# A change to a kernel

A Trainium2 kernel in raw Bass. Each change is traced through the code before it is run; then its result is given, and at the end why.

## The inputs

From the reference program:

~~~python
kernel_name = 'mk_adj_preln_d1_adj_r2_ff9b28'
_drawn_inputs = setup_inputs
def setup_inputs(seed: int=0):
    np.random.seed(seed)
    _w = jnp.asarray
    def _rec_inputs():
        import jax
        import jax.numpy as jnp
        _gk = jax.random.key(seed)
        x = -0.0005963 + 1.001 * jax.random.normal(jax.random.fold_in(_gk, 1), (2048, 256), jnp.float32)
        _w = (1.0 + jnp.arange(2048, dtype=jnp.float32)) ** (-0.5)
        _w = _w / _w.mean()
        _pij = jnp.clip(0.0078125 * _w[:, None] * _w[None, :], 0.0, 1.0)
        _a = jax.random.uniform(jax.random.fold_in(_gk, 2), (2048, 2048)) < _pij
        _af = _a.astype(jnp.float32)
        adj = _af
        return (x, adj)
    x, adj = _rec_inputs()
    def _L0_gnn_setup():
        import jax, jax.numpy as jnp
        import numpy as np
        N = 3072
        D_IN = 256
        D_OUT = 256
        DENSITY = 0.005
        key = jax.random.key(seed)
        ks = jax.random.split(key, 12)
        x = jax.random.normal(ks[0], (N, D_IN), dtype=jnp.float32)
        adj_a = (jax.random.uniform(ks[1], (N, N)) < DENSITY).astype(jnp.float32)
        adj_b = (jax.random.uniform(ks[2], (N, N)) < DENSITY).astype(jnp.float32)
        W_sa = jax.random.normal(ks[3], (D_IN, D_OUT), dtype=jnp.float32) * (1.414 / np.sqrt(D_IN + D_OUT))
        a_sa = jax.random.normal(ks[4], (1, 2 * D_OUT), dtype=jnp.float32) * (1.414 / np.sqrt(1 + 2 * D_OUT))
        stdv = 1.0 / np.sqrt(D_OUT)
        W_gcnb = jax.random.uniform(ks[5], (D_IN, D_OUT), minval=-stdv, maxval=stdv, dtype=jnp.float32)
        b_gcnb = jax.random.uniform(ks[6], (D_OUT,), minval=-stdv, maxval=stdv, dtype=jnp.float32)
        s = 1.0 / np.sqrt(2 * D_IN)
        Wa = jax.random.uniform(ks[7], (1, 2 * D_IN), minval=-s, maxval=s, dtype=jnp.float32)
        ba = jax.random.uniform(ks[8], (1,), minval=-s, maxval=s, dtype=jnp.float32)
        Wb = jax.random.uniform(ks[9], (1, 2 * D_IN), minval=-s, maxval=s, dtype=jnp.float32)
        bb = jax.random.uniform(ks[10], (1,), minval=-s, maxval=s, dtype=jnp.float32)
        return {'x': x, 'adj_a': adj_a, 'adj_b': adj_b, 'W_sa': W_sa, 'a_sa': a_sa, 'W_gcnb': W_gcnb, 'b_gcnb': b_gcnb, 'Wa': Wa, 'ba': ba, 'Wb': Wb, 'bb': bb}
    _L0_gnn_all = _L0_gnn_setup()
    _L0_gnn_in = {k: v for k, v in _L0_gnn_all.items() if k in ('W_sa', 'a_sa', 'W_gcnb', 'b_gcnb', 'Wa', 'ba', 'Wb', 'bb')}
    del _L0_gnn_all
    return {'x': x, 'adj': adj, 'L0_gnn_W_sa': _L0_gnn_in['W_sa'], 'L0_gnn_a_sa': _L0_gnn_in['a_sa'], 'L0_gnn_W_gcnb': _L0_gnn_in['W_gcnb'], 'L0_gnn_b_gcnb': _L0_gnn_in['b_gcnb'], 'L0_gnn_Wa': _L0_gnn_in['Wa'], 'L0_gnn_ba': _L0_gnn_in['ba'], 'L0_gnn_Wb': _L0_gnn_in['Wb'], 'L0_gnn_bb': _L0_gnn_in['bb']}
def setup_inputs(seed=0):
    import zlib
    import numpy as np
    out = dict(_drawn_inputs(seed))
    spreads = {}
    factors = {'L0_gnn_W_sa': 2.942, 'L0_gnn_a_sa': 8.0, 'L0_gnn_b_gcnb': 23.426, 'L0_gnn_Wa': 4.262}
    for name, (base, spread) in spreads.items():
        noise = np.random.default_rng([zlib.crc32(name.encode()), seed]).standard_normal(out[name].shape)
        drawn = base * np.exp(spread * noise) if base else spread * noise
        out[name] = jnp.asarray(drawn.astype(out[name].dtype))
    for name, factor in factors.items():
        out[name] = (out[name] * factor).astype(out[name].dtype)
    return out
~~~

## The kernel

This version passes the check below. Parts that the changes do not touch are left out, as marked.

~~~python
from contextlib import ExitStack
import math
import concourse.bass as bass
from concourse import mybir
F32 = mybir.dt.float32
F16 = mybir.dt.float16
ALU = mybir.AluOpType
ACT = mybir.ActivationFunctionType
P = 128
N = 2048
D = 256
NT = N // P
KT = D // P
GT = 4
NG = NT // GT
CW = 512
NC = N // CW
# ... lines 18 to 20 left out
ZRING = 3
LAG = 2
ESLOT = 12
ADJ = 3
AGG = 3
BANK = 512
H_SCALE = 2.0 ** 8
W_SCALE = 2.0 ** 5
PROD = H_SCALE * W_SCALE
MV_SCALE = 2.0 ** 4
E_SCALE = 2.0 ** 15
FAR = 60000.0
LN_EPS = 1e-5
SUM_EPS = 1e-5
SLOPE = 0.01
SL, SR, CA, CB = range(4)
# ... lines 37 to 64 stand in the diff
        var_s = sb("var_s", [P, NT], F32)
        neg_mean = sb("neg_mean", [P, NT], F32)
        rstd = sb("rstd", [P, NT], F32)
        shift = sb("shift", [P, NT], F32)
        nat_hi = sb("nat_hi", [P, NT, D], F16)
        nat_lo = sb("nat_lo", [P, NT, D], F16)
# ... lines 71 to 77 stand in the diff
        eps_col = sb("eps_col", [P, NT], F32)
        gate_c = sb("gate_c", [P, NT, 2], F32)
        sl_row = sb("sl_row", [P, N], F32)
# ... lines 81 to 92 stand in the diff
        gate_t = sb("gate_t", [P, 2, 2, 2], F32)
        gate_b = sb("gate_b", [P, 2, 2], F32)
        den = sb("den", [P, 2, 2], F32)
        rden = sb("rden", [P, 2, 2], F32)
        weight_a = sb("weight_a", [P, 2, 2], F32)
        part_b = sb("part_b", [P, 2, D], F32)
# ... lines 99 to 115 stand in the diff
        rstd_ready = sem("rstd_ready")
        norm_ready = sem("norm_ready")
        h0_done = sem("h0_done")
        nat_high = sem("nat_high")
        nat_ready = sem("nat_ready")
        turned = sem("turned")
        h0t_high = sem("h0t_high")
        h0t_ready = sem("h0t_ready")
        wide_product = sem("wide_product")
        exs_ready = sem("exs_ready")
        factors_done = sem("factors_done")
        scales_ready = sem("scales_ready")
        mv_high = sem("mv_high")
        mv_ready = sem("mv_ready")
        column_done = sem("column_done")
        column_high = sem("column_high")
        narrow_ready = sem("narrow_ready")
        sl_turned = sem("sl_turned")
        sl_ready = sem("sl_ready")
# ... lines 135 to 145 left out
        gate_arg = sem("gate_arg")
        b_read = sem("b_read")
        gate_tanh = sem("gate_tanh")
        gate_b_done = sem("gate_b_done")
        b_gated = sem("b_gated")
        a_done = sem("a_done")
        den_done = sem("den_done")
        rden_done = sem("rden_done")
        weight_done = sem("weight_done")
        a_read = sem("a_read")
        tanh_done = sem("tanh_done")
        res_ready = sem("res_ready")
        wt_sb = c_sb[:, C_WT:C_END].rearrange("p (k d) -> p k d", k=KT)
        wl_bank = ps[:, 7, 0:2 * KT].rearrange("p (k n) -> p k n", k=KT)
        last_halves = (slice(D // 2, D), slice(0, D // 2))
        last_banks = (3, 1)
# ... lines 162 to 169 stand in the diff
            sp.wait_ge(res_ready, NPAIR)
            sp.dma_start(out[:, NT - 2, :], res[:, 1, 0, :]).then_inc(res_free[1], 16)
            for k, cols in enumerate(last_halves):
                sp.wait_ge(res_ready, NPAIR + 1 + k)
                sp.dma_start(out[:, NT - 1, cols], res[:, 1, 1, cols]).then_inc(res_free[1], 16)
            sp.wait_ge(res_free[0], 16 * (NPAIR // 2))
            sp.wait_ge(res_free[1], 16 * (NPAIR // 2 + 2))
        @block.gpsimd
        def _(pool):
# ... lines 179 to 224 stand in the diff
            load_adj(7)
# ... lines 226 to 264 stand in the diff
                    act.wait_ge(post_product, 2 * (c - AGG) + 2)
                bank = B_BANKS[c]
                act.activation(agg_hi[:, c % AGG, :, :], ps[:, bank:bank + 2, :], ACT.Copy, scale=1.0 / H_SCALE)\
                    .then_inc(agg_high, 1)
            def act_exp(n):
                act.wait_ge(z_done, n + 1)
                act.activation(z[:, n % ZRING, :, :], z[:, n % ZRING, :, :], ACT.Exp, bias=log_e[:, 0:1],
                               scale=SLOPE - 1.0).then_inc(exp_done, 1)
# ... lines 273 to 285 stand in the diff
                if p >= 2:
                    act.wait_ge(weight_done, p - 1)
                act.activation(gate_t[:, p % 2, :, :], gate_in[:, p % 2, :, :], ACT.Tanh, scale=0.5).then_inc(gate_tanh, 1)
            def gated(p):
                act.wait_ge(b_read, p + 1)
                act.wait_ge(gate_b_done, p + 1)
                if p >= 2:
                    act.wait_ge(a_read, p - 1)
                for q in range(2):
                    ins = act.activation(gated_b[:, p % 2, q, :], part_b[:, q, :], ACT.Copy, scale=gate_b[:, p % 2, q:q + 1])
                ins.then_inc(b_gated, 1)
# ... lines 297 to 339 stand in the diff
                    agg_highs(1)
                    half_added(3)
                if n == 10:
                    agg_highs(2)
                    gates(0)
                if n == 11:
                    gated(0)
                if n == 13:
                    gates(1)
                if n == 14:
                    gated(1)
                    squashed(0, 0)
                if n == 16:
                    squashed(1, 1)
                if n == 19:
                    agg_highs(3)
# ... lines 356 to 364 left out
                if 4 * p + 10 >= NE:
                    gates(p)
                if 4 * p + 11 >= NE:
                    gated(p)
                if 4 * p + 14 >= NE:
                    squashed(p, p)
            gates(6)
            gated(6)
            squashed(6, 6)
            gates(7)
            gated(7)
            squashed(7, 7, slice(0, 1))
            for k, cols in enumerate(last_halves):
# ... lines 378 to 421 stand in the diff
                dve.wait_ge(agg_high, c + 1)
                bank = B_BANKS[c]
                dve.scalar_tensor_tensor(out=agg_lo[:, c % AGG, :, :], in0=ps[:, bank:bank + 2, :], scalar=1.0 / H_SCALE,
                                         in1=agg_hi[:, c % AGG, :, :], op0=ALU.mult, op1=ALU.subtract).then_inc(agg_ready, 1)
            def dve_far(n):
                c, j = n // JP, 2 * (n % JP)
                dve.wait_ge(adj_landed[piece_of(c, j)], 16)
                if n >= 2:
                    dve.wait_ge(z_done, n - 1)
                dve.tensor_scalar(far[:, n % 2, :, :], adj16[:, c % ADJ, j:j + 2, :], -FAR, FAR, ALU.mult, ALU.add)\
                    .then_inc(far_ready, 1)
            def dve_z(n):
                c, j = n // JP, 2 * (n % JP)
                if j == 0:
                    dve.wait_ge(sl_ready, c + 1)
                if n >= ZRING:
                    dve.wait_ge(e_ready, n - ZRING + 1)
                dve.wait_ge(far_ready, n + 1)
                for u in range(2):
                    ins = dve.scalar_tensor_tensor(out=z[:, n % ZRING, u, :], in0=sl_row[:, c * CW:(c + 1) * CW],
                                                   scalar=exs[:, j + u, SR:SR + 1], in1=far[:, n % 2, u, :],
                                                   op0=ALU.add, op1=ALU.max)
                ins.then_inc(z_done, 1)
            def dve_low(n):
                dve.wait_ge(e_high, n + 1)
                s = 2 * (n % ESLOT)
                dve.tensor_tensor(e_lo[:, s:s + 2, :], z[:, n % ZRING, :, :], e_hi[:, s:s + 2, :], ALU.subtract)\
                    .then_inc(e_ready, 1)
            def b_parts(p):
                dve.wait_ge(post_product, p + 1)
                if p == 0:
                    dve.wait_ge(narrow_ready, 2)
                if p >= 2:
                    dve.wait_ge(gate_tanh, p - 1)
                dve.scalar_tensor_tensor(out=gate_in[:, p % 2, :, :], in0=ps[:, 6:8, D:D + 2], scalar=1.0 / W_SCALE,
# ... lines 457 to 463 stand in the diff
                dve.wait_ge(gate_tanh, p + 1)
                if p >= 2:
                    dve.wait_ge(b_gated, p - 1)
                dve.tensor_scalar(gate_b[:, p % 2, :], gate_t[:, p % 2, :, 1], 1.0, None, ALU.add).then_inc(gate_b_done, 1)
            def a_weights(p, n, done, q=slice(0, 2)):
                s = p % 2
                ts = slice(2 * p + q.start, 2 * p + q.stop)
                banks = slice(2 * s + q.start, 2 * s + q.stop)
                dve.wait_ge(a_done, done)
                dve.tensor_tensor(den[:, s, q], ps[:, banks, D], eps_col[:, ts], ALU.add).then_inc(den_done, 1)
                dve.wait_ge(den_done, n + 1)
                dve.reciprocal(rden[:, s, q], den[:, s, q]).then_inc(rden_done, 1)
                dve.wait_ge(rden_done, n + 1)
                dve.scalar_tensor_tensor(out=weight_a[:, s, q], in0=gate_t[:, s, q, 0], scalar=1.0, in1=rden[:, s, q],
                                         op0=ALU.add, op1=ALU.mult).then_inc(weight_done, 1)
            def logits(p, n, q=range(2)):
# ... lines 480 to 484 left out
                for qq in q:
                    ins = dve.scalar_tensor_tensor(out=logit[:, s, qq, :], in0=ps[:, 2 * s + qq, 0:D],
                                                   scalar=weight_a[:, s, qq:qq + 1], in1=gated_b[:, s, qq, :],
                                                   op0=ALU.mult, op1=ALU.add)
                ins.then_inc(a_read, 1)
            def results(p, n, q=slice(0, 2), cols=slice(0, D)):
                s = p % 2
                dve.wait_ge(tanh_done, n + 1)
                if p >= 2:
                    dve.wait_ge(res_free[s], 16 * (p // 2))
                if p == 0:
                    dve.wait_ge(xh_ready, NG)
                ts = slice(2 * p + q.start, 2 * p + q.stop)
                dve.scalar_tensor_tensor(out=res[:, s, q, cols], in0=logit[:, s, q, cols], scalar=0.5, in1=x_sb[:, ts, cols],
                                         op0=ALU.mult, op1=ALU.add).then_inc(res_ready, 1)
            def a_side(p):
                a_weights(p, p, p + 1)
# ... lines 502 to 530 stand in the diff
                    dve_far(n + 1)
                dve_z(n)
                if n >= LAG:
                    dve_low(n - LAG)
                if n == 2:
                    agg_lows(0)
                if n == 7:
                    agg_lows(1)
                if n == 10:
                    b_parts(0)
                    agg_lows(2)
                if n == 11:
                    b_gates(0)
# ... lines 544 to 580 left out
            b_gates(7)
            a_weights(7, 7, 8, slice(0, 1))
            logits(7, 7, range(1))
            results(7, 7, slice(0, 1))
            a_weights(7, 8, 9, slice(1, 2))
            for k, cols in enumerate(last_halves):
                dve.wait_ge(weight_done, 9)
                dve.wait_ge(a_done, 9 + k)
                dve.scalar_tensor_tensor(out=logit[:, 1, 1, cols], in0=ps[:, last_banks[k], cols],
                                         scalar=weight_a[:, 1, 1:2], in1=gated_b[:, 1, 1, cols],
                                         op0=ALU.mult, op1=ALU.add).then_inc(a_read, 1)
                results(7, 8 + k, slice(1, 2), cols)
        @block.tensor
# ... lines 594 to 632 stand in the diff
                    pe.wait_ge(mv_ready, NT)
                if j0 == 0 and c >= 2:
# ... lines 635 to 642 stand in the diff
                                            adj16[:, c % ADJ, j, :], start=(j == 0 and h == 0), stop=(j == NT - 1 and h == 1))
                if j1 == NT:
                    ins.then_inc(b_done, 1)
# ... lines 646 to 652 stand in the diff
                    pe.wait_ge(agg_ready, c + 1)
# ... lines 654 to 660 stand in the diff
                s = (2 * (c * JP + j // 2)) % (2 * ESLOT) + j % 2
                i1 = slice(tile * P, (tile + 1) * P)
                pe.matmul(ps[:, bank, cols], e_hi[:, s, i1], mv_lo[:, j, cols], start=(j == 0), stop=False)
                pe.matmul(ps[:, bank, cols], e_hi[:, s, i1], mv_hi[:, j, cols], start=False, stop=False)
                return pe.matmul(ps[:, bank, cols], e_lo[:, s, i1], mv_hi[:, j, cols], start=False, stop=(j == NT - 1))
            def a_pair(p):
                c, pr = p // 2, p % 2
                if p == 0:
                    pe.wait_ge(sl_ready, NG)
                    pe.wait_ge(narrow_ready, 1)
                    pe.wait_ge(mv_ready, NT)
                if p >= 2:
                    pe.wait_ge(a_read, p - 1)
                for j in range(NT):
                    if j % 2 == 0 and pr == 0:
                        pe.wait_ge(e_ready, c * JP + j // 2 + 1)
                    for q in range(2):
                        ins = a_products(2 * (p % 2) + q, c, j, 2 * pr + q)
                    if j == NT - 1:
                        ins.then_inc(a_done, 1)
                    elif j % 2 == 1 and pr == 1:
                        ins.then_inc(e_used, 1)
                    if j == NT // 2:
                        post(p)
            def last_pair():
                p, c = NPAIR - 1, NC - 1
                pe.wait_ge(a_read, p - 1)
                for j in range(NT):
                    ins = a_products(2, c, j, 2)
                    if j == NT // 2:
                        post(p)
                ins.then_inc(a_done, 1)
                for k, cols in enumerate(last_halves):
                    if k == 1:
                        pe.wait_ge(a_read, p)
                    width = D // 2 + (1 if k == 0 else 0)
# ... lines 697 to 702 stand in the diff
                    ins = pe.matmul(wl_bank[:, k, :], wt_sb[:, m, k * P:(k + 1) * P],
                                    c_sb[:, C_AVEC + 2 * m:C_AVEC + 2 * m + 2], start=(m == 0), stop=(m == KT - 1))
# ... lines 705 to 726 stand in the diff
            b_products(3, 0, 16)
            for p in range(2, NPAIR - 1):
                a_pair(p)
            last_pair()
def kernel(x, adj, L0_gnn_W_sa, L0_gnn_a_sa, L0_gnn_W_gcnb, L0_gnn_b_gcnb, L0_gnn_Wa, L0_gnn_ba, L0_gnn_Wb, L0_gnn_bb):
    import numpy as np
    import concourse.bacc as bacc
    from concourse.bass_utils import run_bass_kernel_spmd
    x, adj, w_sa, a_sa, w_g, b_g, w_a, b_a, w_b, b_b = (np.asarray(a) for a in (
        x, adj, L0_gnn_W_sa, L0_gnn_a_sa, L0_gnn_W_gcnb, L0_gnn_b_gcnb, L0_gnn_Wa, L0_gnn_ba, L0_gnn_Wb, L0_gnn_bb))
# ... lines 737 to 750 stand in the diff
    out = nc.dram_tensor("out", (P, NT, D), F32, kind="ExternalOutput").ap()
    build(nc, *args, out)
    got = run_bass_kernel_spmd(nc, [arrays], core_ids=[0])
    return np.asarray(got.results[0]["out"]).transpose(1, 0, 2).reshape(N, D)
~~~

## The check

Each version is built for the chip and then run in the instruction-level simulator with its race detector on. The run must end, and the outputs must be finite and agree with the reference within bounds. A version can fail by a data race, a semaphore race, a deadlock, NaN or inf, wrong values, a read of memory that it has not written, or a refusal by the build. The simulator fills memory that was never written with NaN and refuses most reads of bytes that still belong to an earlier tile. The race detector takes semaphore waits and drains, with what follows from them, as order. Queue order serves between TensorE's matmuls and transposes, except in the row-tile case below; on another engine it does not order a compute instruction's write after an earlier compute instruction's read, whatever the distance. It also counts as data races, when nothing orders them, two engines on one PSUM bank and 32-partition quadrant, reads included; two matmuls from different row tiles of one tiling mode into one bank and quadrant; and two Pool instructions in which different Q7 cores both read or both write the same 16 partitions, the cores being counted from each operand's start partition. A wait on an engine's compute instruction covers its earlier compute instructions. Most reads of SBUF or PSUM bytes last written under another tensor's name are refused, padding included.

## Change 1, to the kernel above

~~~diff
--- before.py
+++ after.py
@@ -37,28 +37,39 @@
 NX = 4
 WA = D + NX
 WG = D + 2
-C_AVEC, C_BAB, C_BIAS = 0, 4, 6
-C_WT = C_BIAS + D
+C_AVEC, C_WT = 0, 4
 C_END = C_WT + KT * D
-WIDE_BANKS = (2, 3, 6, 7)
+R_BAB, R_BIAS = 0, 2
+R_END = R_BIAS + D
+NU = NT // 2
+WARM = 16
+X_PARTS = ((0, 2), (2, 4), (4, 8), (8, 12), (12, 16))
+WIDE_BANKS = (2, 6)
 B_BANKS = (4, 6, 4, 4)
 ADJ_PIECES = ((0, 0, 4), (0, 4, 8), (0, 8, 16), (1, 0, 8), (1, 8, 16), (2, 0, 8), (2, 8, 16), (3, 0, 8), (3, 8, 16))
+def x_part(u):
+    return next(i for i, (lo, hi) in enumerate(X_PARTS) if lo <= 2 * u < hi)
 def piece_of(c, j):
     return next(i for i, (pc, lo, hi) in enumerate(ADJ_PIECES) if pc == c and lo <= j < hi)
-def build(nc, x, adj_t, weights, consts, out):
+def build(nc, x, adj_t, w_wide, w_post, consts, rows, out):
     with ExitStack() as ctx:
         def sb(name, shape, dt):
             return ctx.enter_context(nc.sbuf_tensor(name, shape, dt))
         def sem(name):
             return ctx.enter_context(nc.semaphore(name))
         ps = ctx.enter_context(nc.psum_tensor("ps", [P, 8, BANK], F32))
-        w_sb = sb("w_sb", [P, KT, WA + WG], F32)
+        wa_sb = sb("wa_sb", [P, KT, WA], F32)
+        wg_sb = sb("wg_sb", [P, KT, WG], F32)
         c_sb = sb("c_sb", [P, C_END], F32)
-        w_hi = sb("w_hi", [P, KT, WA + WG], F16)
-        w_lo = sb("w_lo", [P, KT, WA + WG], F16)
+        r_sb = sb("r_sb", [P, R_END], F32)
+        wa_hi = sb("wa_hi", [P, KT, WA], F16)
+        wa_lo = sb("wa_lo", [P, KT, WA], F16)
+        wg_hi = sb("wg_hi", [P, KT, WG], F16)
+        wg_lo = sb("wg_lo", [P, KT, WG], F16)
         ident = sb("ident", [P, P], F32)
         log_e = sb("log_e", [P, 1], F32)
-        power = sb("power", [P, GT], F32)
+        log_s = sb("log_s", [P, 1], F32)
+        power = sb("power", [P, 2], F32)
         x_sb = sb("x_sb", [P, NT, D], F32)
         stats = sb("stats", [P, NT, 6], F32)
         mean_var = sb("mean_var", [P, NT, 2], F32)
@@ -71,7 +82,6 @@
         mv_hi = sb("mv_hi", [P, NT, D + 2], F16)
         mv_lo = sb("mv_lo", [P, NT, D + 2], F16)
         exs = sb("exs", [P, NT, NX], F32)
-        factor_r = sb("factor_r", [P, NT], F32)
         factor_l = sb("factor_l", [P, NT], F32)
         scale_a = sb("scale_a", [P, NT], F32)
         column = sb("column", [P, NT], F32)
@@ -81,12 +91,11 @@
         adj16 = sb("adj16", [P, ADJ, NT, CW], F16)
         e_hi = sb("e_hi", [P, 2 * ESLOT, CW], F16)
         e_lo = sb("e_lo", [P, 2 * ESLOT, CW], F16)
-        scratch = sb("scratch", [P, 4096], F32)
-        h0 = scratch[:, 0:2048].rearrange("p (s t d) -> p s t d", s=2, t=GT)
-        h0t_hi = scratch[:, 2048:3072].bitcast(F16).rearrange("p (s k n) -> p s k n", s=2, k=KT)
-        h0t_lo = scratch[:, 3072:4096].bitcast(F16).rearrange("p (s k n) -> p s k n", s=2, k=KT)
-        z = scratch[:, 0:ZRING * 2 * CW].rearrange("p (s u n) -> p s u n", s=ZRING, u=2)
-        far = scratch[:, ZRING * 2 * CW:4096].bitcast(F16).rearrange("p (s u n) -> p s u n", s=2, u=2)
+        h0t_hi = e_hi[:, 16:24, :].rearrange("p (k s) n -> p k (s n)", k=KT)
+        h0t_lo = e_lo[:, 16:24, :].rearrange("p (k s) n -> p k (s n)", k=KT)
+        zeros = e_hi[:, 0, :]
+        z = sb("z", [P, ZRING, 2, CW], F32)
+        far = sb("far", [P, 2, 2, CW], F16)
         agg_hi = sb("agg_hi", [P, AGG, KT, CW], F16)
         agg_lo = sb("agg_lo", [P, AGG, KT, CW], F16)
         gate_in = sb("gate_in", [P, 2, 2, 2], F32)
@@ -99,17 +108,23 @@
         gated_b = sb("gated_b", [P, 2, 2, D], F32)
         logit = sb("logit", [P, 2, 2, D], F32)
         res = sb("res", [P, 2, 2, D], F32)
-        x_landed = [sem(f"x_landed{g}") for g in range(NG)]
+        x_landed = [sem(f"x_landed{i}") for i in range(len(X_PARTS))]
+        x_back = [sem(f"x_back{g}") for g in range(NG)]
         c_landed = sem("c_landed")
-        w_landed = sem("w_landed")
+        wa_landed = sem("wa_landed")
+        wg_landed = sem("wg_landed")
+        rows_landed = sem("rows_landed")
         adj_landed = [sem(f"adj_landed{i}") for i in range(len(ADJ_PIECES))]
         res_free = [sem(f"res_free{s}") for s in range(2)]
         ident_ready = sem("ident_ready")
         consts_ready = sem("consts_ready")
         wl_product = sem("wl_product")
         wl_ready = sem("wl_ready")
-        w_high = sem("w_high")
-        w_ready = sem("w_ready")
+        zeros_ready = sem("zeros_ready")
+        wa_high = sem("wa_high")
+        wa_ready = sem("wa_ready")
+        wg_high = sem("wg_high")
+        wg_ready = sem("wg_ready")
         stats_done = sem("stats_done")
         moments_done = sem("moments_done")
         var_ready = sem("var_ready")
@@ -162,8 +177,22 @@
         block = ctx.enter_context(nc.Block())
         @block.sync
         def _(sp):
+            def load_x(i):
+                lo, hi = X_PARTS[i]
+                sp.dma_start(x_sb[:, lo:hi, :], x[:, lo:hi, :]).then_inc(x_landed[i], 16)
+            load_x(0)
+            load_x(1)
+            sp.dma_start(c_sb[:, :], consts).then_inc(c_landed, 16)
+            sp.dma_start(wa_sb[:, :, :], w_wide).then_inc(wa_landed, 16)
+            for i in range(2, len(X_PARTS)):
+                load_x(i)
+            sp.dma_start(wg_sb[:, :, :], w_post).then_inc(wg_landed, 16)
+            sp.dma_start(r_sb[:, :], rows).then_inc(rows_landed, 16)
+            sp.wait_ge(turned, NU)
+            sp.wait_ge(nat_ready, NU)
             for g in range(NG):
-                sp.dma_start(x_sb[:, g * GT:(g + 1) * GT, :], x[:, g * GT:(g + 1) * GT, :]).then_inc(x_landed[g], 16)
+                ts = slice(g * GT, (g + 1) * GT)
+                sp.dma_start(x_sb[:, ts, :], x[:, ts, :]).then_inc(x_back[g], 16)
             for p in range(NPAIR - 1):
                 sp.wait_ge(res_ready, p + 1)
                 sp.dma_start(out[:, 2 * p:2 * p + 2, :], res[:, p % 2, :, :]).then_inc(res_free[p % 2], 16)
@@ -179,46 +208,44 @@
             def load_adj(i):
                 c, lo, hi = ADJ_PIECES[i]
                 pool.dma_start(adj16[:, c % ADJ, lo:hi, :], adj_t[c, :, lo:hi, :]).then_inc(adj_landed[i], 16)
-            def norms(g):
-                ts = slice(g * GT, (g + 1) * GT)
-                pool.wait_ge(var_ready, g + 1)
+            def norms(u):
+                ts = slice(2 * u, 2 * u + 2)
+                pool.wait_ge(var_ready, u + 1)
                 pool.tensor_tensor(rstd[:, ts], var_s[:, ts], power[:, :], ALU.pow).then_inc(rstd_ready, 1)
-                pool.wait_ge(rstd_ready, g + 1)
+                pool.wait_ge(rstd_ready, u + 1)
                 pool.tensor_tensor(shift[:, ts], neg_mean[:, ts], rstd[:, ts], ALU.mult).then_inc(norm_ready, 1)
-            def scales(g):
-                ts = slice(g * GT, (g + 1) * GT)
-                pool.wait_ge(factors_done, g + 1)
-                pool.tensor_scalar(scale_a[:, ts], factor_r[:, ts], MV_SCALE / PROD, None, ALU.mult).then_inc(scales_ready, 1)
             pool.memset(power[:, :], -0.5).then_inc(ident_ready, 1)
             pool.memset(ident[:, :], 0.0).then_inc(ident_ready, 1)
             pool.wait_ge(ident_ready, 2)
             pool.affine_select(out=ident[:, :], in_=ident[:, :], compare_op=ALU.not_equal, fill=1.0,
                                base=0, pattern=[[-1, P]], channel_multiplier=1).then_inc(ident_ready, 1)
-            pool.wait_ge(x_landed[1], 16)
+            pool.wait_ge(x_landed[0], 16)
             load_adj(0)
             norms(0)
+            norms(1)
             load_adj(1)
-            norms(1)
+            norms(2)
+            norms(3)
             load_adj(2)
+            norms(4)
             load_adj(3)
-            norms(2)
+            norms(5)
             load_adj(4)
-            scales(0)
-            norms(3)
-            scales(1)
+            norms(6)
+            norms(7)
             load_adj(5)
             load_adj(6)
-            scales(2)
-            scales(3)
-            pool.tensor_scalar(column[:, :], factor_r[:, :], MV_SCALE, None, ALU.mult).then_inc(column_done, 1)
+            pool.wait_ge(scales_ready, NU)
+            pool.tensor_scalar(column[:, :], scale_a[:, :], PROD, None, ALU.mult).then_inc(column_done, 1)
             pool.wait_ge(column_done, 1)
             pool.tensor_copy(mv_hi[:, :, D], column[:, :]).then_inc(column_high, 1)
             pool.wait_ge(column_high, 1)
             pool.tensor_tensor(mv_lo[:, :, D], column[:, :], mv_hi[:, :, D], ALU.subtract).then_inc(narrow_ready, 1)
+            pool.wait_ge(factors_done, 1)
             pool.tensor_scalar(eps_col[:, :], factor_l[:, :], SUM_EPS * E_SCALE * MV_SCALE, None, ALU.mult)
-            pool.wait_ge(exs_ready, 2 * NG)
+            pool.wait_ge(rows_landed, 16)
             for m in range(2):
-                ins = pool.tensor_scalar(gate_c[:, :, m], exs[:, :, CA + m], c_sb[:, C_BAB + m:C_BAB + m + 1], None, ALU.add)
+                ins = pool.tensor_scalar(gate_c[:, :, m], exs[:, :, CA + m], r_sb[:, R_BAB + m:R_BAB + m + 1], None, ALU.add)
             ins.then_inc(narrow_ready, 1)
             pool.wait_ge(b_done, 1)
             pool.wait_ge(far_ready, JP)
@@ -226,39 +253,30 @@
             load_adj(8)
         @block.scalar
         def _(act):
-            act.dma_start(c_sb[:, :], consts).then_inc(c_landed, 16)
-            act.wait_ge(x_landed[0], 16)
-            act.dma_start(w_sb[:, :, :], weights).then_inc(w_landed, 16)
-            def h0_tiles(g):
-                act.wait_ge(norm_ready, g + 1)
-                if g >= 2:
-                    act.wait_ge(turned, g - 1)
-                    act.wait_ge(nat_ready, g - 1)
-                for t in range(g * GT, (g + 1) * GT):
-                    act.activation(h0[:, g % 2, t % GT, :], x_sb[:, t, :], ACT.Relu, bias=shift[:, t:t + 1],
+            def h0_tiles(u):
+                act.wait_ge(norm_ready, u + 1)
+                for t in range(2 * u, 2 * u + 2):
+                    act.activation(x_sb[:, t, :], x_sb[:, t, :], ACT.Relu, bias=shift[:, t:t + 1],
                                    scale=rstd[:, t:t + 1]).then_inc(h0_done, 1)
-            def nat_highs(g):
-                act.wait_ge(h0_done, (g + 1) * GT)
-                act.activation(nat_hi[:, g * GT:(g + 1) * GT, :], h0[:, g % 2, :, :], ACT.Copy).then_inc(nat_high, 1)
-            def h0t_highs(g):
-                act.wait_ge(turned, g + 1)
-                if g >= 2:
-                    act.wait_ge(wide_product, (g - 1) * GT)
-                for k in range(KT):
-                    act.activation(h0t_hi[:, g % 2, k, :], ps[:, k, :], ACT.Copy).then_inc(h0t_high, 1)
-            def factors(g):
-                ts = slice(g * GT, (g + 1) * GT)
-                act.wait_ge(exs_ready, 2 * g + 2)
-                act.activation(factor_r[:, ts], exs[:, ts, SR], ACT.Exp, scale=-SLOPE)
-                act.activation(factor_l[:, ts], exs[:, ts, SL], ACT.Exp, scale=SLOPE).then_inc(factors_done, 1)
-            def mv_highs(g):
-                act.wait_ge(scales_ready, g + 1)
-                for t in range(g * GT, (g + 1) * GT):
-                    act.activation(mv_hi[:, t, 0:D], ps[:, WIDE_BANKS[t % GT], 0:D], ACT.Copy,
+            def nat_highs(u):
+                ts = slice(2 * u, 2 * u + 2)
+                act.wait_ge(h0_done, 2 * u + 2)
+                act.activation(nat_hi[:, ts, :], x_sb[:, ts, :], ACT.Copy).then_inc(nat_high, 1)
+            def h0t_highs(u):
+                act.wait_ge(turned, u + 1)
+                act.activation(h0t_hi[:, :, 2 * u * P:(2 * u + 2) * P], ps[:, 0:KT, (u % 2) * 2 * P:(u % 2 + 1) * 2 * P],
+                               ACT.Copy).then_inc(h0t_high, 1)
+            def mv_highs(u):
+                act.wait_ge(exs_ready, u + 1)
+                act.activation(scale_a[:, 2 * u:2 * u + 2], exs[:, 2 * u:2 * u + 2, SR], ACT.Exp, bias=log_s[:, 0:1],
+                               scale=-SLOPE).then_inc(scales_ready, 1)
+                act.wait_ge(scales_ready, u + 1)
+                for t in range(2 * u, 2 * u + 2):
+                    act.activation(mv_hi[:, t, 0:D], ps[:, WIDE_BANKS[u % 2] + t % 2, 0:D], ACT.Copy,
                                    scale=scale_a[:, t:t + 1]).then_inc(mv_high, 1)
-            def sl_rows(g):
-                act.wait_ge(sl_turned, g + 1)
-                act.activation(sl_row[:, g * CW:(g + 1) * CW], ps[:, 0, :], ACT.Copy).then_inc(sl_ready, 1)
+            def sl_rows(c):
+                act.wait_ge(sl_turned, c + 1)
+                act.activation(sl_row[:, c * CW:(c + 1) * CW], ps[:, c % 2, :], ACT.Copy).then_inc(sl_ready, 1)
             def agg_highs(c):
                 act.wait_ge(b_done, c + 1)
                 if c >= AGG:
@@ -273,13 +291,14 @@
             def act_high(n):
                 if n >= ESLOT:
                     act.wait_ge(e_used, n - ESLOT + 1)
+                elif n == 8:
+                    act.wait_ge(wide_product, NT)
                 act.wait_ge(exp_done, n + 1)
                 s = 2 * (n % ESLOT)
                 act.activation(e_hi[:, s:s + 2, :], z[:, n % ZRING, :, :], ACT.Copy).then_inc(e_high, 1)
             def half_added(g):
                 xs = x_sb[:, g * GT:(g + 1) * GT, :]
-                act.wait_ge(h0_done, NT)
-                act.wait_ge(moments_done, NT)
+                act.wait_ge(x_back[g], 16)
                 act.activation(xs, xs, ACT.Copy, bias=0.5).then_inc(xh_ready, 1)
             def gates(p):
                 act.wait_ge(gate_arg, p + 1)
@@ -297,43 +316,36 @@
             def squashed(p, n, q=slice(0, 2), cols=slice(0, D)):
                 act.wait_ge(a_read, n + 1)
                 act.activation(logit[:, p % 2, q, cols], logit[:, p % 2, q, cols], ACT.Tanh, scale=0.25).then_inc(tanh_done, 1)
+            act.wait_ge(wl_product, 1)
+            act.wait_ge(wa_landed, 16)
+            act.activation(wa_sb[:, :, D:D + 2], wl_bank, ACT.Copy).then_inc(wl_ready, 1)
             h0_tiles(0)
-            act.wait_ge(wl_product, 1)
-            act.wait_ge(w_landed, 16)
-            act.activation(w_sb[:, :, D:D + 2], wl_bank, ACT.Copy).then_inc(wl_ready, 1)
-            act.wait_ge(wl_ready, 1)
-            act.activation(w_hi[:, :, 0:WA], w_sb[:, :, 0:WA], ACT.Copy, scale=W_SCALE).then_inc(w_high, 1)
             h0t_highs(0)
+            h0_tiles(1)
             nat_highs(0)
-            h0_tiles(1)
-            h0t_highs(1)
-            nat_highs(1)
-            factors(0)
-            h0_tiles(2)
-            mv_highs(0)
+            act.wait_ge(consts_ready, 1)
+            for u in range(NU):
+                if u + 1 < NU:
+                    h0t_highs(u + 1)
+                if u + 2 < NU:
+                    h0_tiles(u + 2)
+                if u + 1 < NU:
+                    nat_highs(u + 1)
+                mv_highs(u)
+            act.activation(factor_l[:, :], exs[:, :, SL], ACT.Exp, scale=SLOPE).then_inc(factors_done, 1)
             sl_rows(0)
-            h0t_highs(2)
-            nat_highs(2)
-            factors(1)
-            h0_tiles(3)
-            mv_highs(1)
             sl_rows(1)
-            h0t_highs(3)
-            nat_highs(3)
-            factors(2)
-            mv_highs(2)
-            act.activation(w_hi[:, :, WA:], w_sb[:, :, WA:], ACT.Copy, scale=W_SCALE).then_inc(w_high, 1)
-            factors(3)
-            sl_rows(2)
-            mv_highs(3)
-            sl_rows(3)
-            act.wait_ge(consts_ready, 1)
+            act.wait_ge(wg_landed, 16)
+            act.activation(wg_hi[:, :, :], wg_sb[:, :, :], ACT.Copy, scale=W_SCALE).then_inc(wg_high, 1)
             for n in range(NE):
                 act_exp(n)
                 if n >= 1:
                     act_high(n - 1)
+                if n == 0:
+                    agg_highs(0)
                 if n == 1:
-                    agg_highs(0)
+                    sl_rows(2)
+                    sl_rows(3)
                 if n in (2, 3, 4):
                     half_added(n - 2)
                 if n == 6:
@@ -378,44 +390,49 @@
                 squashed(7, 8 + k, slice(1, 2), cols)
         @block.vector
         def _(dve):
-            dve.memset(log_e[:, :], math.log(E_SCALE)).then_inc(consts_ready, 1)
-            def moments(g):
-                dve.wait_ge(x_landed[g], 16)
-                for t in range(g * GT, (g + 1) * GT):
+            dve.memset(zeros, 0.0).then_inc(zeros_ready, 1)
+            dve.memset(log_e[:, :], math.log(E_SCALE))
+            dve.memset(log_s[:, :], math.log(MV_SCALE / PROD)).then_inc(consts_ready, 1)
+            def moments(u):
+                dve.wait_ge(x_landed[x_part(u)], 16)
+                for t in range(2 * u, 2 * u + 2):
                     dve.bn_stats(stats[:, t, :], x_sb[:, t, :]).then_inc(stats_done, 1)
-                for t in range(g * GT, (g + 1) * GT):
+                for t in range(2 * u, 2 * u + 2):
                     dve.wait_ge(stats_done, t + 1)
                     dve.bn_aggr(mean_var[:, t, :], stats[:, t, :]).then_inc(moments_done, 1)
-                ts = slice(g * GT, (g + 1) * GT)
-                dve.wait_ge(moments_done, (g + 1) * GT)
+                ts = slice(2 * u, 2 * u + 2)
+                dve.wait_ge(moments_done, 2 * u + 2)
                 dve.tensor_scalar(neg_mean[:, ts], mean_var[:, ts, 0], -1.0, None, ALU.mult)
                 dve.tensor_scalar(var_s[:, ts], mean_var[:, ts, 1], LN_EPS, H_SCALE ** -2, ALU.add, ALU.mult)\
                     .then_inc(var_ready, 1)
-            def w_lows(part):
-                cols = slice(0, WA) if part == 0 else slice(WA, WA + WG)
-                dve.wait_ge(w_high, part + 1)
-                dve.scalar_tensor_tensor(out=w_lo[:, :, cols], in0=w_sb[:, :, cols], scalar=W_SCALE,
-                                         in1=w_hi[:, :, cols], op0=ALU.mult, op1=ALU.subtract).then_inc(w_ready, 1)
-            def h0t_lows(g):
-                for k in range(KT):
-                    dve.wait_ge(h0t_high, g * KT + k + 1)
-                    dve.tensor_tensor(h0t_lo[:, g % 2, k, :], ps[:, k, :], h0t_hi[:, g % 2, k, :], ALU.subtract)\
-                        .then_inc(h0t_ready, 1)
-            def nat_lows(g):
-                dve.wait_ge(nat_high, g + 1)
-                ts = slice(g * GT, (g + 1) * GT)
-                dve.tensor_tensor(nat_lo[:, ts, :], h0[:, g % 2, :, :], nat_hi[:, ts, :], ALU.subtract).then_inc(nat_ready, 1)
-            def narrow_results(g):
-                for h in range(2):
-                    t = g * GT + 2 * h
-                    bank = WIDE_BANKS[2 * h]
-                    dve.wait_ge(wide_product, t + 2)
-                    dve.tensor_scalar(exs[:, t:t + 2, :], ps[:, bank:bank + 2, D:D + NX], 1.0 / PROD, None, ALU.mult)\
-                        .then_inc(exs_ready, 1)
-            def mv_lows(g):
-                for t in range(g * GT, (g + 1) * GT):
+            def w_wide():
+                dve.wait_ge(wl_ready, 1)
+                dve.tensor_scalar(wa_hi[:, :, :], wa_sb[:, :, :], W_SCALE, None, ALU.mult).then_inc(wa_high, 1)
+                dve.wait_ge(wa_high, 1)
+                dve.scalar_tensor_tensor(out=wa_lo[:, :, :], in0=wa_sb[:, :, :], scalar=W_SCALE, in1=wa_hi[:, :, :],
+                                         op0=ALU.mult, op1=ALU.subtract).then_inc(wa_ready, 1)
+            def w_post_low():
+                dve.wait_ge(wg_high, 1)
+                dve.scalar_tensor_tensor(out=wg_lo[:, :, :], in0=wg_sb[:, :, :], scalar=W_SCALE, in1=wg_hi[:, :, :],
+                                         op0=ALU.mult, op1=ALU.subtract).then_inc(wg_ready, 1)
+            def h0t_lows(u):
+                dve.wait_ge(h0t_high, u + 1)
+                cols = slice(2 * u * P, (2 * u + 2) * P)
+                dve.tensor_tensor(h0t_lo[:, :, cols], ps[:, 0:KT, (u % 2) * 2 * P:(u % 2 + 1) * 2 * P], h0t_hi[:, :, cols],
+                                  ALU.subtract).then_inc(h0t_ready, 1)
+            def nat_lows(u):
+                ts = slice(2 * u, 2 * u + 2)
+                dve.wait_ge(nat_high, u + 1)
+                dve.tensor_tensor(nat_lo[:, ts, :], x_sb[:, ts, :], nat_hi[:, ts, :], ALU.subtract).then_inc(nat_ready, 1)
+            def narrow_results(u):
+                bank = WIDE_BANKS[u % 2]
+                dve.wait_ge(wide_product, 2 * u + 2)
+                dve.tensor_scalar(exs[:, 2 * u:2 * u + 2, :], ps[:, bank:bank + 2, D:D + NX], 1.0 / PROD, None, ALU.mult)\
+                    .then_inc(exs_ready, 1)
+            def mv_lows(u):
+                for t in range(2 * u, 2 * u + 2):
                     dve.wait_ge(mv_high, t + 1)
-                    dve.scalar_tensor_tensor(out=mv_lo[:, t, 0:D], in0=ps[:, WIDE_BANKS[t % GT], 0:D],
+                    dve.scalar_tensor_tensor(out=mv_lo[:, t, 0:D], in0=ps[:, WIDE_BANKS[u % 2] + t % 2, 0:D],
                                              scalar=scale_a[:, t:t + 1], in1=mv_hi[:, t, 0:D],
                                              op0=ALU.mult, op1=ALU.subtract).then_inc(mv_ready, 1)
             def agg_lows(c):
@@ -457,7 +474,7 @@
                                          in1=gate_c[:, 2 * p:2 * p + 2, :], op0=ALU.mult, op1=ALU.add).then_inc(gate_arg, 1)
                 if p >= 1:
                     dve.wait_ge(b_gated, p)
-                bias = c_sb[:, C_BIAS:C_BIAS + D].rearrange("p (o d) -> p o d", o=1).broadcast_to([P, 2, D])
+                bias = r_sb[:, R_BIAS:R_BIAS + D].rearrange("p (o d) -> p o d", o=1).broadcast_to([P, 2, D])
                 dve.scalar_tensor_tensor(out=part_b[:, :, :], in0=ps[:, 6:8, 0:D], scalar=1.0 / W_SCALE, in1=bias,
                                          op0=ALU.mult, op1=ALU.add).then_inc(b_read, 1)
             def b_gates(p):
@@ -502,29 +519,20 @@
                 logits(p, p)
             moments(0)
             moments(1)
-            w_lows(0)
+            w_wide()
             h0t_lows(0)
+            moments(2)
             nat_lows(0)
-            moments(2)
-            narrow_results(0)
-            h0t_lows(1)
-            nat_lows(1)
-            mv_lows(0)
-            moments(3)
-            narrow_results(1)
-            h0t_lows(2)
-            nat_lows(2)
-            mv_lows(1)
-            narrow_results(2)
-            h0t_lows(3)
-            nat_lows(3)
-            mv_lows(2)
-            narrow_results(3)
-            w_lows(1)
-            mv_lows(3)
-            dve.wait_ge(h0t_ready, NG * KT)
-            dve.wait_ge(wide_product, NT)
-            dve.wait_ge(exs_ready, 2 * NG)
+            for u in range(NU):
+                if u + 1 < NU:
+                    h0t_lows(u + 1)
+                if u + 3 < NU:
+                    moments(u + 3)
+                narrow_results(u)
+                if u + 1 < NU:
+                    nat_lows(u + 1)
+                mv_lows(u)
+            w_post_low()
             dve_far(0)
             for n in range(NE):
                 if n + 1 < NE:
@@ -594,39 +602,39 @@
         def _(pe):
             three = [(k, a, b) for k in range(KT) for a, b in ((0, 0), (0, 1), (1, 0))]
             h0t = (h0t_hi, h0t_lo)
-            w2 = (w_hi, w_lo)
+            wa2 = (wa_hi, wa_lo)
+            wg2 = (wg_hi, wg_lo)
             nat = (nat_hi, nat_lo)
             agg = (agg_hi, agg_lo)
-            def turn(g):
-                if g >= 1:
-                    pe.wait_ge(h0t_ready, g * KT)
-                if g >= 2:
-                    pe.wait_ge(sl_ready, g - 1)
+            def turn(u):
+                if u >= 2:
+                    pe.wait_ge(h0t_ready, u - 1)
+                for t in range(2 * u, 2 * u + 2):
+                    pe.wait_ge(h0_done, t + 1)
+                    for k in range(KT):
+                        cols = slice(t % 4 * P, (t % 4 + 1) * P)
+                        ins = pe.transpose(ps[:, k, cols], x_sb[:, t, k * P:(k + 1) * P], ident[:, :])
+                ins.then_inc(turned, 1)
+            def wide(u):
+                pe.wait_ge(h0t_ready, u + 1)
+                if u == 0:
+                    pe.wait_ge(wa_ready, 1)
+                for t in range(2 * u, 2 * u + 2):
+                    if u >= 2:
+                        pe.wait_ge(mv_ready, t - 3)
+                    for i, (k, a, b) in enumerate(three):
+                        ins = pe.matmul(ps[:, WIDE_BANKS[u % 2] + t % 2, 0:WA], h0t[a][:, k, t * P:(t + 1) * P],
+                                        wa2[b][:, k, :], start=(i == 0), stop=(i == len(three) - 1))
+                    ins.then_inc(wide_product, 1)
+            def sl_rows(c):
+                pe.wait_ge(exs_ready, 2 * c + 2)
+                if c < 2:
+                    pe.wait_ge(h0t_ready, NU)
+                else:
+                    pe.wait_ge(sl_ready, c - 1)
                 for t in range(GT):
-                    pe.wait_ge(h0_done, g * GT + t + 1)
-                    for k in range(KT):
-                        ins = pe.transpose(ps[:, k, t * P:(t + 1) * P], h0[:, g % 2, t, k * P:(k + 1) * P], ident[:, :])
-                ins.then_inc(turned, 1)
-            def wide(g):
-                pe.wait_ge(h0t_ready, (g + 1) * KT)
-                if g == 0:
-                    pe.wait_ge(w_ready, 1)
-                    pe.wait_ge(wl_ready, 1)
-                for t in range(GT):
-                    if g:
-                        pe.wait_ge(mv_ready, g * GT + t - GT + 1)
-                    for i, (k, a, b) in enumerate(three):
-                        ins = pe.matmul(ps[:, WIDE_BANKS[t], 0:WA], h0t[a][:, g % 2, k, t * P:(t + 1) * P],
-                                        w2[b][:, k, 0:WA], start=(i == 0), stop=(i == len(three) - 1))
-                    ins.then_inc(wide_product, 1)
-            def sl_rows(g):
-                pe.wait_ge(exs_ready, 2 * g + 2)
-                pe.wait_ge(h0t_ready, min(g + 2, NG) * KT)
-                if g:
-                    pe.wait_ge(sl_ready, g)
-                for t in range(GT):
-                    ins = pe.transpose(ps[:, 0, t * P:(t + 1) * P],
-                                       exs[:, g * GT + t, SL:SL + 1].broadcast_to([P, P]), ident[:, :])
+                    ins = pe.transpose(ps[:, c % 2, t * P:(t + 1) * P],
+                                       exs[:, c * GT + t, SL:SL + 1].broadcast_to([P, P]), ident[:, :])
                 ins.then_inc(sl_turned, 1)
             def b_products(c, j0, j1):
                 if j0 == 0 and c == 1:
@@ -635,8 +643,8 @@
                     pe.wait_ge(agg_ready, 1 if c == 2 else 3)
                 for j in range(j0, j1):
                     pe.wait_ge(adj_landed[piece_of(c, j)], 16)
-                    if c == 0 and j % GT == 0:
-                        pe.wait_ge(nat_ready, j // GT + 1)
+                    if c == 0:
+                        pe.wait_ge(nat_ready, j // 2 + 1)
                     for k in range(KT):
                         for h in range(2):
                             ins = pe.matmul(ps[:, B_BANKS[c] + k, :], nat[h][:, j, k * P:(k + 1) * P],
@@ -646,7 +654,7 @@
             def post(p):
                 c, pr = p // 2, p % 2
                 if p == 0:
-                    pe.wait_ge(w_ready, 2)
+                    pe.wait_ge(wg_ready, 1)
                     pe.wait_ge(agg_ready, 2)
                 else:
                     pe.wait_ge(b_read, p)
@@ -654,7 +662,7 @@
                 for q in range(2):
                     cols = slice((2 * pr + q) * P, (2 * pr + q + 1) * P)
                     for i, (k, a, b) in enumerate(three):
-                        ins = pe.matmul(ps[:, 6 + q, 0:WG], agg[a][:, c % AGG, k, cols], w2[b][:, k, WA:WA + WG],
+                        ins = pe.matmul(ps[:, 6 + q, 0:WG], agg[a][:, c % AGG, k, cols], wg2[b][:, k, :],
                                         start=(i == 0), stop=(i == len(three) - 1))
                 ins.then_inc(post_product, 1)
             def a_products(bank, c, j, tile, cols=slice(0, D + 1)):
@@ -697,6 +705,9 @@
                     for j in range(NT):
                         ins = a_products(last_banks[k], c, j, 3, slice(cols.start, cols.start + width))
                     ins.then_inc(a_done, 1)
+            pe.wait_ge(zeros_ready, 1)
+            for i in range(WARM):
+                pe.matmul(ps[:, 6, :], zeros[:, 0:P], zeros, start=True, stop=True)
             pe.wait_ge(c_landed, 16)
             for k in range(KT):
                 for m in range(KT):
@@ -705,22 +716,17 @@
             ins.then_inc(wl_product, 1)
             pe.wait_ge(ident_ready, 3)
             turn(0)
-            wide(0)
-            turn(1)
-            b_products(0, 0, 4)
-            wide(1)
+            for u in range(NU):
+                if u + 1 < NU:
+                    turn(u + 1)
+                wide(u)
+                b_products(0, 2 * u, 2 * u + 2)
             sl_rows(0)
-            turn(2)
-            b_products(0, 4, 8)
-            wide(2)
             sl_rows(1)
-            turn(3)
-            b_products(0, 8, 12)
-            wide(3)
+            b_products(1, 0, 8)
             sl_rows(2)
-            b_products(0, 12, 16)
             sl_rows(3)
-            b_products(1, 0, 16)
+            b_products(1, 8, 16)
             b_products(2, 0, 16)
             a_pair(0)
             a_pair(1)
@@ -737,14 +743,15 @@
     left = np.stack([w_a.reshape(2, D)[0], w_b.reshape(2, D)[0]], axis=1)
     right = np.stack([w_a.reshape(2, D)[1], w_b.reshape(2, D)[1]], axis=1)
     room = np.zeros((D, 2), w_sa.dtype)
-    weights = np.concatenate([w_sa, room, right, w_g, left], axis=1).reshape(KT, P, WA + WG).transpose(1, 0, 2)
+    w_wide = np.concatenate([w_sa, room, right], axis=1).reshape(KT, P, WA).transpose(1, 0, 2)
+    w_post = np.concatenate([w_g, left], axis=1).reshape(KT, P, WG).transpose(1, 0, 2)
     wt = w_sa.T.reshape(KT, P, D).transpose(1, 0, 2).reshape(P, KT * D)
     a_vec = a_sa.reshape(2, KT, P).transpose(2, 1, 0).reshape(P, 2 * KT)
-    rows = [np.broadcast_to(v.reshape(1, -1), (P, v.size)) for v in (b_a, b_b, b_g)]
-    consts = np.concatenate([a_vec, *rows, wt], axis=1)
+    rows = np.concatenate([np.broadcast_to(v.reshape(1, -1), (P, v.size)) for v in (b_a, b_b, b_g)], axis=1)
+    consts = np.concatenate([a_vec, wt], axis=1)
     x_l = x.reshape(NT, P, D).transpose(1, 0, 2)
     adj_t = adj.reshape(NC, CW, NT, P).transpose(0, 3, 2, 1)
-    arrays = {"x": x_l, "adj_t": adj_t, "weights": weights, "consts": consts}
+    arrays = {"x": x_l, "adj_t": adj_t, "w_wide": w_wide, "w_post": w_post, "consts": consts, "rows": rows}
     arrays = {f"in_{k}": np.ascontiguousarray(v) for k, v in arrays.items()}
     nc = bacc.Bacc("TRN2", target_bir_lowering=False, num_devices=1)
     args = [nc.dram_tensor(k, v.shape, mybir.dt.from_np(v.dtype), kind="ExternalInput").ap() for k, v in arrays.items()]
~~~

### Trace

1. The hunks in diff order.
 - Constants: `WIDE_BANKS=(2, 6)`, `X_PARTS`, `NU=8`, `WARM=16`; consts split into `c_sb` and `r_sb`, weights into `wa_*` and `wg_*`.
 - Tensors: `scratch` goes; `h0t_hi` and `h0t_lo` become views of `e_hi[:, 16:24]` and `e_lo[:, 16:24]`; `zeros` is `e_hi[:, 0, :]`; `z` and `far` are own tensors; `factor_r` goes and `log_s` comes.
 - SP: x in five parts, then the weights, and a second x load on `x_back`.
 - Pool: `norms` by tile pairs; `scales` goes.
 - ACT: relu in place in `x_sb`; `h0t_highs(u)` reads banks 0 and 1 in halves; `scale_a` comes from Exp; `sl_rows` alternates banks 0 and 1.
 - DVE: all early work by pairs.
 - PE: warm matmuls into bank 6, `turn(u)` into half of banks 0 and 1, `wide(u)` into banks 2,3 or 6,7, and b products interleaved.
 - Host: arrays split to match.

2. Shapes and space. `z` takes 3*2*512*4 = 12288 bytes and `far` 2*2*512*2 = 4096 bytes, together the 16384 of the old `scratch`. The h0t view has k=2, s=4, n=512, so 2048 columns, which is N. `power` is now [P,2] against `var_s[:, ts]` of two columns. These fit.

3. Is `zeros` written before PE reads it, and read before `act_high(0)` overwrites slots 0 and 1? `dve.memset(zeros, 0.0)` raises `zeros_ready`, on which PE waits. `act_high(0)` waits `exp_done` 1, which descends through `z_done` and `sl_ready` from `sl_turned`, a PE increment after the warm matmuls. Both directions are ordered. The warm output in bank 6 is next overwritten by PE itself in `wide(1)`.

4. Does in-place relu destroy x before the statistics are read? `h0_tiles(u)` waits `norm_ready` u+1, from Pool's `var_ready` u+1, from DVE's `moments_done` 2u+2, from `stats_done`. For u=0 and u=7 both bn_stats reads are finished. The reload waits `turned` 8 and `nat_ready` 8; the latter covers `nat_highs(7)` through `nat_high`, and `half_added` waits `x_back`. Closed.

5. Weights. ACT waits `wl_product` and `wa_landed`, writes `wa_sb[:, :, D:D+2]`, and increments `wl_ready`. DVE's `w_wide` waits `wl_ready`, then `wa_high`. `wide(0)` waits `wa_ready`, so bank 7 has also been read by ACT before `wide(1)` touches it. `wg_hi` is written after `wg_landed`, and `wg_lo` after `wg_high`.

6. Wide banks. `wide(2)`, t=4, waits `mv_ready` 1, and t=5 waits 2; bank 2's t=0 and bank 3's t=1 readers are done. At u=7, t=14 waits 11 and t=15 waits 12, whose banks 6 and 7 held tiles 10 and 11. `narrow_results(u)` finishes before ACT's `mv_highs(u)` through `exs_ready`. `mv_lows` for tile t waits `mv_high` t+1, so ACT and DVE do not meet in one of these banks.

7. Now banks 0 and 1. `turn(u)` holds `if u >= 2: pe.wait_ge(h0t_ready, u - 1)` and writes `ps[:, k, cols]` with `cols = slice(t % 4 * P, ...)`. Tiles 0,1 use columns 0 to 255 of both banks; tiles 2,3 use columns 256 to 511 of the same two banks. The bytes alternate properly. The bank does not: the Trainium skill's PSUM page says collisions go by bank and 32-partition quadrant, disjoint columns included. The check counts them likewise. Is `turn(1)` ordered against the readers of `turn(0)`?

8. The ACT reader first. ACT's queue is `h0_tiles(0)`, `h0t_highs(0)`, `h0_tiles(1)`. `turn(1)` waits `h0_done` 3 for its first tile, which comes from `h0_tiles(1)`, after `h0t_highs(0)`. A wait on a compute instruction covers its engine's earlier compute instructions, so this reader is closed.

9. The DVE reader. The queue is `moments(0)`, `moments(1)`, `w_wide()`, `h0t_lows(0)`, `moments(2)`. `h0t_lows(0)` reads `ps[:, 0:KT, 0:256]` after `h0t_high` 1. `turn(1)` needs `h0_done` 3 and 4, which need `norm_ready` 2, then `var_ready` 2, from `moments(1)`; that stands before `h0t_lows(0)`. `turn(1)` has no `h0t_ready` wait because u is 1. The first PE wait on `h0t_ready` is in `wide(0)`, issued after `turn(1)`.

10. The opposite direction: does `h0t_lows(0)` wait for `turn(1)`? Its waits are `h0t_high` 1, which follows `turned` 1 only, and the `w_wide` chain through `wl_ready`. Neither includes `turned` 2. So PE writes banks 0 and 1 on all quadrants while DVE may read them, with nothing between. The old code had `pe.wait_ge(h0t_ready, g * KT)` for every g from 1.

11. A middle trip, u=4: `turn(4)` waits `h0t_ready` 3, covering lows 0 to 2, and `h0_done` 9. The latter reaches back to `var_ready` 5, from `moments(4)`, which DVE issues in its loop at u=1 after `h0t_lows(2)`. `h0t_lows(3)` is not covered. The last, `turn(7)`, waits `h0t_ready` 6 and misses `h0t_lows(6)`. Also `h0t_highs(1)` on ACT waits only `turned` 2, so it can read banks 0 and 1 beside DVE's `h0t_lows(0)`; reads against reads count too.

12. Remaining places. `sl_rows(0)` on PE waits `h0t_ready` 8 and `sl_rows(2)` waits `sl_ready` 1, so bank reuse is clean there. `act_high(8)` waits `wide_product` 16 before overwriting the h0t slots 16 and 17. No cycle appears: PE's `turn(1)` depends on ACT work that needs, of PE's increments, only `wl_product` and `turned` 1, both issued before `turn(1)`, and `b_products(0, 0, 2)` needs `nat_ready` 1, fed before `wide(1)`.

13. Weighing: values and waits look complete byte by byte, so wrong numbers or a hang are unlikely. The half-bank double buffering in banks 0 and 1 leaves PE writes and DVE reads unordered from `turn(1)` on, as well as the ACT reads of `h0t_highs(1)` and the DVE reads of `h0t_lows(0)`. The forecast is a data race of the PSUM bank kind, first at `turn(1)` or `h0t_highs(1)` against `h0t_lows(0)`.

Verdict before the run: it fails with a data race (chance of passing: 5 in 100).

### Result

The version failed with a data race.

~~~text
PsumBankConflict: PSUM bank conflict (core 0): PE WRITE(ps) and the earlier DVE READ(ps) both use PSUM bank 0, partitions 0-31, and nothing orders them: the earlier instruction is DVE instruction #18 and engine PE is only synchronized with DVE instructions through #15.
Prior Instruction I-541 : DVE TensorTensor wait:S[h0t_high]>=1 out=[dt.float16@e_lo_set+8192:[[12288, 128], [2048, 2], [1, 256]]] in=[dt.float32@ps_set:[[4096, 128], [512, 2], [1, 256]], dt.float16@e_hi_set+8192:[[12288, 128], [2048, 2], [1, 256]]] op=AluOpType.subtract  update:S[h0t_ready]++1
Current Instruction I-1195 :  PE Matmult wait:S[h0_done]>=3 out=[dt.float32@ps_set+256:[[4096, 128], [1, 128]]] in=[dt.float32@ident_set:[[128, 128], [1, 128]], dt.float32@x_sb_set+512:[[4096, 128], [1, 128]]] start_tensor_calc=True stop_tensor_calc=True is_transpose=True tile_size=(128, 128) tile_position=(0, 0) 
~~~

## Trying a fix

Steps 7 to 11 found this fault. I-541 is `h0t_lows(0)`, DVE #18; I-1195, with `h0_done` 3 and offset 256, is the first transpose of `turn(1)`. DVE #15, which PE has observed, precedes #18. Each `turn(u)` must wait for `h0t_ready` u.

~~~diff
--- before.py
+++ after.py
@@ -608,6 +608,6 @@
             agg = (agg_hi, agg_lo)
             def turn(u):
-                if u >= 2:
-                    pe.wait_ge(h0t_ready, u - 1)
+                if u >= 1:
+                    pe.wait_ge(h0t_ready, u)
                 for t in range(2 * u, 2 * u + 2):
                     pe.wait_ge(h0_done, t + 1)
~~~

`turn(u)` now follows `h0t_lows(u - 1)`, and through `h0t_high` also the ACT reader. `h0t_highs(u)` waits for `turned` u+1, so the ACT and DVE reads separate too. The new wait closes no cycle: the lows need only earlier turns and wide products, and `w_wide` needs `wl_product`, issued before `turn(0)`. The wide banks, the x reload and the reused e slots trace as ordered. A hidden fault in left-out lines is the remaining risk. Chance of passing: 90 in 100.

The patched version passed the check.

The pass confirms that `pe.wait_ge(h0t_ready, u)` cures the fault, though the patched version was not run on a chip. It gives up the overlap of `turn(u)` with `h0t_lows(u - 1)`, which the alternating halves had allowed. The forecast's "the lows need only earlier turns and wide products" is too narrow: they also need the x loads and Pool's `norms`. Its conclusion that no cycle closes stands.

## Why change 1 failed

Between two engines, PSUM order is owed by bank and 32-partition quadrant, even for disjoint columns; the message and the Trainium skill's PSUM page both give that rule. Before the change, `pe.wait_ge(h0t_ready, g * KT)` held each turn from g=1 behind the previous group's DVE reads of both banks. That page measures such overlaps on trn2 as an error with wrong reads, so a run on the chip could fail in the same way if the two coincide in time.

The trace in hindsight. The forecast before the run was right. Steps 7, 9 and 10 decided it, and they hold. Step 1 misstates the SP order: `consts` and `w_wide` are loaded after x parts 0 and 1 and before parts 2 to 4, which changes nothing in the verdict. The second pairing of step 11, `h0t_highs(1)` reading beside `h0t_lows(0)`, was not reported. The patched version separates it too, since `h0t_highs(1)` waits for `turned` 2 and `turn(1)` now waits for `h0t_ready` 1. The pass also fits steps 3 to 6 and 12, whose lines it keeps.

To carry over. When a PSUM buffer is double-buffered by halves of a bank, check that every access to one half is ordered, one way or the other, against the other engines' accesses to the other half on the same quadrants, reads against reads and first trips included, since disjoint columns of one bank and quadrant still conflict.
